# Three-engine pipeline for splitting the node table into bf16 parts, and a data-dependent trip count for the expert tile loop

A Trainium2 kernel in raw Bass, reviewed for correctness before it was run.

## The reference

~~~python
import numpy as np
import jax
import jax.numpy as jnp
def _softmax(x, axis=-1):
    return jax.nn.softmax(x, axis=axis)
def _gelu(x):
    return jax.nn.gelu(x, approximate=True)
def _silu(x):
    return jax.nn.silu(x)
def _sigmoid(x):
    return jax.nn.sigmoid(x)
def _layernorm(x, axis=-1, eps=1e-05):
    m = jnp.mean(x, axis=axis, keepdims=True)
    v = jnp.var(x, axis=axis, keepdims=True)
    return (x - m) / jnp.sqrt(v + eps)
def _scatter_add(tgt, idx, src, axis=0):
    return tgt.at[idx].add(src)
def _segment_sum(src, seg, n):
    return jax.ops.segment_sum(src, seg, n)
kernel_name = 'mk_gnn_ffn_d1_gnn_r8_9bacb8'
def setup_inputs(seed: int=0):
    np.random.seed(seed)
    _w = jnp.asarray
    def _rec_inputs():
        import jax
        import jax.numpy as jnp
        _gk = jax.random.key(seed)
        x = -0.0003713 + 1 * jax.random.normal(jax.random.fold_in(_gk, 1), (6250, 256), jnp.float32)
        src = jax.random.randint(jax.random.fold_in(_gk, 2), (200000,), 0, 6250, jnp.int32)
        dst = jnp.minimum((6250 * jax.random.uniform(jax.random.fold_in(_gk, 3), (200000,)) ** 2.0).astype(jnp.int32), 49999)
        _o = jnp.argsort(dst, stable=True)
        src = src[_o]
        dst = dst[_o]
        return (x, src, dst)
    x, src, dst = _rec_inputs()
    def _L0_gnn_setup():
        import jax, jax.numpy as jnp
        import numpy as np
        N_NODES = 6250
        def gcn_conv(x, W, b, src, dst, n_nodes):
            h = x @ W
            ones = jnp.ones(src.shape[0], dtype=h.dtype)
            deg = jax.ops.segment_sum(ones, dst, num_segments=n_nodes) + 1.0
            dinv = jax.lax.rsqrt(deg)
            norm = dinv[src] * dinv[dst]
            msg = h[src] * norm[:, None]
            agg = jax.ops.segment_sum(msg, dst, num_segments=n_nodes)
            agg = agg + h * (dinv * dinv)[:, None]
            return agg + b
        key = jax.random.key(seed)
        k1, k2, k3, k4 = jax.random.split(key, 4)
        embedding = jax.random.normal(k1, (N_NODES, 256), dtype=jnp.float32)
        edge_index = jax.random.randint(k2, (2, 100000), 0, N_NODES, dtype=jnp.int64)
        W1 = jax.random.normal(k3, (256, 64), dtype=jnp.float32) / np.sqrt(256.0)
        b1 = jnp.zeros((64,), dtype=jnp.float32)
        W2 = jax.random.normal(k4, (64, 256), dtype=jnp.float32) / np.sqrt(64.0)
        b2 = jnp.zeros((256,), dtype=jnp.float32)
        return {'embedding': embedding, 'edge_index': edge_index, 'W1': W1, 'b1': b1, 'W2': W2, 'b2': b2}
    _L0_gnn_all = _L0_gnn_setup()
    _L0_gnn_in = {k: v for k, v in _L0_gnn_all.items() if k in ('W1', 'b1', 'W2', 'b2')}
    del _L0_gnn_all
    def _L0_ffn_setup():
        import jax, jax.numpy as jnp
        import numpy as np
        B, S, D, H, E, K = (8, 1024, 256, 1024, 8, 2)
        key = jax.random.key(seed)
        ks = jax.random.split(key, 7)
        s_in = 1.0 / np.sqrt(D)
        s_hid = 1.0 / np.sqrt(H)
        return {'x': jax.random.normal(ks[0], (B, S, D), dtype=jnp.float32), 'Wg': jax.random.uniform(ks[1], (E, D), jnp.float32, -s_in, s_in), 'bg': jax.random.uniform(ks[2], (E,), jnp.float32, -s_in, s_in), 'W1': jax.random.uniform(ks[3], (E, H, D), jnp.float32, -s_in, s_in), 'b1': jax.random.uniform(ks[4], (E, H), jnp.float32, -s_in, s_in), 'W2': jax.random.uniform(ks[5], (E, D, H), jnp.float32, -s_hid, s_hid), 'b2': jax.random.uniform(ks[6], (E, D), jnp.float32, -s_hid, s_hid)}
    _L0_ffn_all = _L0_ffn_setup()
    _L0_ffn_in = {k: v for k, v in _L0_ffn_all.items() if k in ('Wg', 'bg', 'W1', 'b1', 'W2', 'b2')}
    del _L0_ffn_all
    return {'x': x, 'src': src, 'dst': dst, 'L0_gnn_W1': _L0_gnn_in['W1'], 'L0_gnn_b1': _L0_gnn_in['b1'], 'L0_gnn_W2': _L0_gnn_in['W2'], 'L0_gnn_b2': _L0_gnn_in['b2'], 'L0_ffn_Wg': _L0_ffn_in['Wg'], 'L0_ffn_bg': _L0_ffn_in['bg'], 'L0_ffn_W1': _L0_ffn_in['W1'], 'L0_ffn_b1': _L0_ffn_in['b1'], 'L0_ffn_W2': _L0_ffn_in['W2'], 'L0_ffn_b2': _L0_ffn_in['b2']}
def reference(x, src, dst, L0_gnn_W1, L0_gnn_b1, L0_gnn_W2, L0_gnn_b2, L0_ffn_Wg, L0_ffn_bg, L0_ffn_W1, L0_ffn_b1, L0_ffn_W2, L0_ffn_b2):
    import jax
    import jax.numpy as jnp
    def _L0_gnn_ref(embedding, edge_index, W1, b1, W2, b2):
        import jax, jax.numpy as jnp
        import numpy as np
        N_NODES = 6250
        def gcn_conv(x, W, b, src, dst, n_nodes):
            h = x @ W
            ones = jnp.ones(src.shape[0], dtype=h.dtype)
            deg = jax.ops.segment_sum(ones, dst, num_segments=n_nodes) + 1.0
            dinv = jax.lax.rsqrt(deg)
            norm = dinv[src] * dinv[dst]
            msg = h[src] * norm[:, None]
            agg = jax.ops.segment_sum(msg, dst, num_segments=n_nodes)
            agg = agg + h * (dinv * dinv)[:, None]
            return agg + b
        src, dst = (edge_index[0], edge_index[1])
        n = embedding.shape[0]
        h1 = jax.nn.relu(gcn_conv(embedding, W1, b1, src, dst, n))
        h2 = jax.nn.relu(gcn_conv(h1, W2, b2, src, dst, n))
        return h2
    def _L0_ffn_ref(x, Wg, bg, W1, b1, W2, b2):
        import jax, jax.numpy as jnp
        import numpy as np
        B, S, D, H, E, K = (8, 1024, 256, 1024, 8, 2)
        gate_scores = jnp.einsum('bsd,ed->bse', x, Wg) + bg
        topk_scores, topk_idx = jax.lax.top_k(gate_scores, K)
        topk_probs = jax.nn.softmax(topk_scores, axis=-1)
        combine = jnp.sum(topk_probs[..., None] * jax.nn.one_hot(topk_idx, E, dtype=x.dtype), axis=-2)
        out = jnp.zeros_like(x)
        for e in range(E):
            h = jax.nn.relu(jnp.einsum('bsd,hd->bsh', x, W1[e]) + b1[e])
            y = jnp.einsum('bsh,dh->bsd', h, W2[e]) + b2[e]
            out = out + combine[..., e:e + 1] * y
        return out
    edge_index = jnp.stack([src, dst])
    x = x + _L0_gnn_ref(_layernorm(x, axis=-1), edge_index, L0_gnn_W1, L0_gnn_b1, L0_gnn_W2, L0_gnn_b2)
    x = x + _L0_ffn_ref(_layernorm(x, axis=-1)[None], L0_ffn_Wg, L0_ffn_bg, L0_ffn_W1, L0_ffn_b1, L0_ffn_W2, L0_ffn_b2)[0]
    return x
_drawn_inputs = setup_inputs
def setup_inputs(seed=0):
    import zlib
    import numpy as np
    out = dict(_drawn_inputs(seed))
    spreads = {'L0_gnn_b1': (0.0, 0.1), 'L0_gnn_b2': (0.0, 0.1)}
    factors = {'L0_ffn_b1': 5.543, 'L0_ffn_b2': 4.371}
    for name, (base, spread) in spreads.items():
        noise = np.random.default_rng([zlib.crc32(name.encode()), seed]).standard_normal(out[name].shape)
        drawn = base * np.exp(spread * noise) if base else spread * noise
        out[name] = jnp.asarray(drawn.astype(out[name].dtype))
    for name, factor in factors.items():
        out[name] = (out[name] * factor).astype(out[name].dtype)
    return out
~~~

## The kernel before

This version passed the check below.

Parts that the change does not touch are left out, as marked.

~~~python
import concourse.bass as bass
from concourse import mybir
from contextlib import ExitStack
F32 = mybir.dt.float32
BF16 = mybir.dt.bfloat16
F16 = mybir.dt.float16
I32 = mybir.dt.int32
ALU = mybir.AluOpType
ACT = mybir.ActivationFunctionType
AX = mybir.AxisListType.X
P = 128
N, D = 6250, 256
F = 64
EDGES = 200000
NE, H = 8, 1024
DK, HB = D // P, H // P
EPS = 1e-5
CH = 125
NCH = N // CH
BC = 5
NPAIR = NCH // BC // 2
TE = 8
GE = TE * P
NCB = -(-N // P)
NCAP = NCB * P
STEPS, SA, SB = 22, 4, 5
NA, NB = STEPS * SA, STEPS * SB
NG = NA + NB
WA, WB = 32, 72
AW = NCAP + WB
KEYS = NCB * WA
PIECES = (13, 12, 12, 12)
UR = 4
TILES_A = NA * TE + UR
LO = 64
HI = NCAP // LO
UT = 4 * TE
UNITS = -(-EDGES // (UT * P))
FULL_G = EDGES // GE
TAIL_P = (EDGES - FULL_G * GE) // TE
MOST = NCAP // WA + 1
assert sum(PIECES) == NCB and max(PIECES) * WA <= 512 and KEYS <= 2048
assert NG * GE >= EDGES and GE <= 2048
TB = 7
assert NCB % TB == 0
TS = 256
NT = (2 * N + NE * (TS - 1)) // TS
NTP = NT // 2
SHIFT = TS.bit_length() - 1
ZR = 8
ZD = -(-(NT + 1) * TS // (NPAIR * P * ZR))
SLOTS = ZD * NPAIR * P * ZR
BIG = 3.0e38
assert BC * (2 * NPAIR - 1) <= UNITS <= NCH and STEPS % 2 == 0 and NCAP % LO == 0
assert NT % 2 == 0 and N == CH * NCH and NE == 2 * (NPAIR - 1) and NCH == 2 * BC * NPAIR
def gnn_moe(nc, x, src, dst, gW1, gb1, gW2, gb2, Wg, bg, eW1, eb1, eW2, eb2, out):
    table = [nc.dram_tensor(f"table{l}", (NCAP, 3 * F), BF16).ap() for l in range(2)]
    dinv_d = nc.dram_tensor("dinv_d", (NCAP,), F32).ap()
    w1t_d = nc.dram_tensor("w1t_d", (P, NE, DK * H), F32).ap()
    w2t_d = nc.dram_tensor("w2t_d", (P, NE, HB * D), F32).ap()
    x2_d = nc.dram_tensor("x2_d", (N, D), F32).ap()
    slots_x = nc.dram_tensor("slots_x", (SLOTS, D), F32).ap()
    slots_y = nc.dram_tensor("slots_y", (NT * TS, D), F32).ap()
    ctx = ExitStack()
    with ctx:
        def sb(name, shape, dt=F32):
            return ctx.enter_context(nc.sbuf_tensor(name, shape, dt))
        def sem(name):
            return ctx.enter_context(nc.semaphore(name))
        arena = sb("arena", [P, NE * (DK * H + HB * D)])
        taken = [0]
        def carve(parts, cols):
            a = arena[0:parts, taken[0]:taken[0] + cols]
            taken[0] += cols
# ... lines 75 to 91 left out
        base_f = carve(P, NG)
        base_i = carve(P, NG).bitcast(I32)
        in_win = carve(P, NA * TE).rearrange("p (g t) -> p g t", t=TE)
        zeros = carve(P, ZR * D)
        xnb = [carve(CH, BC * D).rearrange("p (c d) -> p c d", c=BC) for _ in range(2)]
        fchunk = [carve(F + 1, CH) for _ in range(2)]
        assert taken[0] <= NE * (DK * H + HB * D)
        w1t = [arena[:, i * DK * H:(i + 1) * DK * H] for i in range(2)]
        w2t = arena[:, NE * DK * H:NE * (DK * H + HB * D)]
        ones_bf = sb("ones_bf", [P, F], BF16)
        ident = sb("ident", [P, P])
        deg_few = sb("deg_few", [HI, LO])
        iota_1 = sb("iota_1", [P, KEYS], F16)
        rest = sb("rest", [P, TB * F])
        lo_s = [sb(f"lo_s{i}", [P, TE], F16) for i in range(2)]
        key_s = [sb(f"key_s{i}", [P, TE]) for i in range(2)]
        keyb_s = [sb(f"keyb_s{i}", [P, TE], F16) for i in range(2)]
        widest = sb("widest", [P, 3])
        reached = sb("reached", [P, 2, MOST])
        passes_i = sb("passes_i", [P, 1], I32)
        idx = [sb(f"idx{i}", [P, SB, TE], I32) for i in range(2)]
        gw1 = sb("gw1", [P, DK, F])
        gw2 = sb("gw2", [F + 1, D])
# ... lines 115 to 148 left out
        R = {n: scratch_of(i * NCH * NE, NCH * NE).rearrange("p (c e) -> p c e", e=NE)
# ... lines 150 to 156 left out
        prob = [sb(f"prob{i}", [P, NCH]) for i in range(2)]
        slot_i = [sb(f"slot_i{i}", [P, NCH], I32) for i in range(2)]
        below = sb("below", [P, P])
        count = sb("count", [P, NE])
        tiles_i = sb("tiles_i", [P, NE], I32)
        tiles_f = sb("tiles_f", [P, NE])
        tile_end = sb("tile_end", [P, NE])
        offset = sb("offset", [P, NE])
        tile_no = sb("tile_no", [P, NT + 1])
        expert_f = sb("expert_f", [P, NT + 1])
        expert_i = sb("expert_i", [P, NT + 1], I32)
        b1_in = sb("b1_in", [NE * HB, P])
        b1c = sb("b1c", [P, NE * HB])
        bank = [ctx.enter_context(nc.psum_tensor(f"bank{i}", [P, 512], F32)) for i in range(8)]
        consts = sem("consts")
        weights_in = sem("weights_in")
        edges_in = sem("edges_in")
        pads_set = sem("pads_set")
        zero_set = sem("zero_set")
        slots_zeroed = sem("slots_zeroed")
        tick = sem("tick")
# ... lines 178 to 182 left out
        w_used = [sem(f"w_used{k}") for k in range(2)]
        w_out = [sem(f"w_out{k}") for k in range(2)]
        span_ready = sem("span_ready")
        span_reduced = sem("span_reduced")
        passes_ready = sem("passes_ready")
        deg_hot, deg_used = sem("deg_hot"), sem("deg_used")
        deg_ready, sqrt_out, dinv_ready = sem("deg_ready"), sem("sqrt_out"), sem("dinv_ready")
        dinv_stored, dinv_in = sem("dinv_stored"), sem("dinv_in")
        scaled = sem("scaled")
        tabT, tabT_copied = sem("tabT"), sem("tabT_copied")
        tab_stored = [sem(f"tab_stored{l}") for l in range(2)]
        agg_done = sem("agg_done")
        norm = [{n: sem(f"{n}_{s}") for n in
                 ("var_ready", "std_ready", "xn_ready", "xT_ready", "xT_copied", "mm_ready", "mm_copied", "x2_ready")}
                for s in ("first", "second")]
        x_in = [[sem(f"x_in{s}{i}") for i in range(2)] for s in range(2)]
        x_free = [[sem(f"x_free{s}{i}") for i in range(2)] for s in range(2)]
        z_ready, z_used = sem("z_ready"), sem("z_used")
        x2_stored = [sem(f"x2_stored{i}") for i in range(2)]
# ... lines 202 to 225 left out
        x_blk = x.rearrange("(b c p) d -> b p c d", c=BC, p=CH)
        x2_blk = x2_d.rearrange("(b c p) d -> b p c d", c=BC, p=CH)
        out_blk = out.rearrange("(b c p) d -> b p c d", c=BC, p=CH)
        zero_rows = slots_x.rearrange("(i z p r) d -> i z p r d", i=NPAIR, z=ZD, p=P)
        sx_t = slots_x.rearrange("(t h p) d -> t p h d", h=2, p=P)
        sy_t = slots_y.rearrange("(t h p) d -> t p h d", h=2, p=P)
        comb = [[arena[0:CH, (3 * i + k) * BC * D:(3 * i + k + 1) * BC * D].rearrange("p (c d) -> p c d", c=BC)
                 for k in range(3)] for i in range(2)]
        cidx = [[sb(f"cidx{i}{k}", [P, BC], I32) for k in range(2)] for i in range(2)]
        def hold(eng, s, value):
            eng.wait_ge(s, value)
            eng.sem_inc(tick, 1)
        block = ctx.enter_context(nc.Block())
        @block.sync
        def _(sp):
            def load_x(s, r, i):
                hold(sp, x_free[s][i], r + 1)
                sp.dma_start(xb[i], x_blk[bass.ds(2 * r + i, 1)].rearrange("o p c d -> (o p) c d")).then_inc(x_in[s][i], 16)
            sp.wait_ge(pads_set, 1)
# ... lines 245 to 255 left out
            sp.wait_ge(zero_set, 1)
            with sp.Fori(0, NPAIR) as r:
                for i in range(2):
                    load_x(0, r, i)
                sp.dma_start(zero_rows[bass.ds(r, 1)].rearrange("o z p r d -> (o p) z (r d)"),
                             zeros.unsqueeze(1).to_broadcast([P, ZD, ZR * D])).then_inc(slots_zeroed, 16)
            sp.wait_ge(dinv_ready, 1)
            sp.dma_start(dinv_d.rearrange("(h l) -> h l", l=LO), deg_few[:, :]).then_inc(dinv_stored, 16)
            sp.wait_ge(dinv_stored, 16)
            sp.dma_start(dinv[:, 0:NCAP], dinv_d.rearrange("(o n) -> o n", o=1).to_broadcast([F, NCAP])).then_inc(dinv_in, 16)
            for l in range(2):
                for m in range(NCB // TB):
                    sp.wait_ge(tabT_copied, (NCB // TB) * l + m + 3)
                    b = slice(m * TB, (m + 1) * TB)
                    sp.dma_start(table[l].rearrange("(c p) f -> p c f", p=P)[:, b],
                                 parts[:, b].rearrange("p b k f -> p b (k f)")).then_inc(tab_stored[l], 16)
            for i in range(2):
                sp.sem_inc(x2_stored[i], 1)
            with sp.Fori(0, NPAIR) as r:
                for i in range(2):
                    hold(sp, x2_stored[i], 16 * r + 1)
                    load_x(1, r, i)
# ... lines 278 to 285 left out
            for k in range(2):
                sp.wait_ge(w_out[k], 16 * NE + 1)
            sp.wait_ge(slots_zeroed, 16 * NPAIR)
            sp.dma_start(w2t, w2t_d.rearrange("p e c -> p (e c)")).then_inc(wt_loaded, 16)
            sp.wait_ge(routed, 1)
            def load_weights(t, i):
                e = sp.value_load(expert_i[0:1, bass.ds(t, 1)], min_val=0, max_val=NE - 1)
                sp.dma_start(w1t[i], w1t_d[:, bass.ds(e, 1), :].rearrange("p o c -> p (o c)")).then_inc(w1_loaded[i], 16)
            def load_tokens(t, i):
                sp.dma_start(tok[i][:, :, :], sx_t[bass.ds(t, 1)].rearrange("o p h d -> (o p) h d")).then_inc(tok_in[i], 16)
            sp.wait_ge(scattered, 16 * 2 * NCH)
            load_tokens(0, 0)
            load_weights(0, 0)
            sp.dma_start(b2_b, eb2.rearrange("(o e) d -> o e d", o=1).to_broadcast([P, NE, D])).then_inc(b2_in, 16)
            with sp.Fori(0, NTP) as r:
                for i in range(2):
                    hold(sp, tokT_ready, 2 * r + i + 1)
                    load_tokens(2 * r + i + 1, 1 - i)
                    load_weights(2 * r + i + 1, 1 - i)
                    hold(sp, y_copied, 2 * r + i + 3)
                    sp.dma_start(sy_t[bass.ds(2 * r + i, 1)].rearrange("o p h d -> (o p) h d"), y[i][:, :, :]).then_inc(y_stored[i], 16)
            for i in range(2):
                sp.wait_ge(y_stored[i], 16 * NTP + 1)
            with sp.Fori(0, NPAIR) as r:
                for i in range(2):
                    hold(sp, out_stored[i], 16 * r + 1)
                    sp.dma_start(comb[i][2], x2_blk[bass.ds(2 * r + i, 1)].rearrange("o p c d -> (o p) c d")).then_inc(x2_in[i], 16)
        @block.gpsimd
        def _(pool):
            nc.gpsimd.memset(dst_i[:, FULL_G:NG, :], N)
            nc.gpsimd.memset(src_i[:, FULL_G:NG, :], 0)
            pool.drain().then_inc(pads_set, 1)
            nc.gpsimd.memset(ident[:, :], 0.0)
            nc.gpsimd.memset(below[:, :], 1.0)
# ... lines 320 to 328 left out
            nc.gpsimd.affine_select(out=below[:, :], in_=below[:, :], compare_op=ALU.is_gt, fill=0.0, base=0,
                                    pattern=[[1, P]], channel_multiplier=-1)
            pool.drain().then_inc(consts, 1)
            nc.gpsimd.memset(zeros, 0.0).then_inc(zero_set, 1)
            def load_expert(e, k):
                w, stage = ((eW1, w1_in), (eW2, w2_in))[k]
                pool.dma_start(stage, w[bass.ds(e, 1)].rearrange("o (b p) c -> p (o b) c", p=P)).then_inc(w_in[k], 16)
            for k in range(2):
                load_expert(0, k)
            with pool.Fori(1, NE) as e:
                for k in range(2):
                    hold(pool, w_used[k], e)
                    load_expert(e, k)
            pool.wait_ge(span_ready, 1)
            nc.gpsimd.partition_all_reduce(span[:, :], span_in[:, :], P, bass.bass_isa.ReduceOp.max).then_inc(span_reduced, 1)
            pool.wait_ge(passes_ready, 1)
            pool.wait_ge(edges_in, 64)
            passes = pool.value_load(passes_i[0:1, 0:1], min_val=1, max_val=MOST)
            for l in range(2):
                L = layer[l]
                pool.wait_ge(tab_stored[l], 16 * (NCB // TB))
                with pool.Fori(0, passes) as j:
                    with pool.Fori(0, STEPS // 2) as st:
                        turn = j * (STEPS // 2) + st
                        for half in range(2):
                            nc.gpsimd.tensor_copy(idx[half][:, :, :], src_i[:, bass.ds(NA + (2 * st + half) * SB, SB), :]).then_inc(L["idx_ready"], 1)
                            hold(pool, L["idx_ready"], 2 * turn + half + 1)
                            for i in range(SB):
                                n = half * SB + i
                                hold(pool, L["done_b"][n % 2], turn * SB + n // 2 + 1)
                                for t in range(TE):
                                    pool.indirect_dma_start(rows[n % 2][:, t, :, :].rearrange("p k f -> p (k f)"), None, table[l],
                                                            bass.IndirectOffsetOnAxis(ap=idx[half][:, i, t:t + 1], axis=0)).then_inc(L["gathered"][n % 2], 16)
            pool.wait_ge(agg_done, 1)
            with pool.Fori(0, NPAIR) as r:
                for i in range(2):
                    hold(pool, norm[1]["xn_ready"], 2 * r + i + 1)
                    nc.gpsimd.tensor_copy(xn[:, bass.ds((2 * r + i) * BC, BC), :], xnb[i]).then_inc(xnb_kept, 1)
            pool.wait_ge(routed, 1)
            pool.wait_ge(xnb_kept, 2 * NPAIR + 2)
            pool.wait_ge(slots_zeroed, 16 * NPAIR)
            for c in range(NCH):
                for k in range(2):
                    pool.indirect_dma_start(slots_x, bass.IndirectOffsetOnAxis(ap=slot_i[k][0:CH, c:c + 1], axis=0),
                                            xn[:, c, :], None).then_inc(scattered, 16)
            for i in range(2):
                pool.wait_ge(y_stored[i], 16 * NTP + 1)
            with pool.Fori(0, NPAIR) as r:
                for i in range(2):
                    hold(pool, out_stored[i], 16 * r + 1)
                    for k in range(2):
                        nc.gpsimd.tensor_copy(cidx[i][k][0:CH, :], slot_i[k][0:CH, bass.ds((2 * r + i) * BC, BC)]).then_inc(cidx_ready[i], 1)
                    hold(pool, cidx_ready[i], 2 * r + 2)
                    for c in range(BC):
                        for k in range(2):
                            pool.indirect_dma_start(comb[i][k][:, c, :], None, slots_y,
                                                    bass.IndirectOffsetOnAxis(ap=cidx[i][k][0:CH, c:c + 1], axis=0)).then_inc(y_gathered[i], 16)
        @block.vector
        def _(dve):
            V = nc.vector
            def layer_norm(s, i, r, dest):
# ... lines 390 to 395 left out
                dve.drain()
                V.tensor_scalar(var[:, :], mv[:, :, 1], EPS, None, ALU.add).then_inc(q["var_ready"], 1)
                hold(dve, q["std_ready"], 2 * r + i + 1)
                V.reciprocal(rstd[:, :], std[:, :])
# ... lines 400 to 434 left out
            dve.wait_ge(deg_used, UNITS + 2)
            V.tensor_scalar(deg_few[:, :], bank[6][0:HI, 0:LO], 1.0, None, ALU.add).then_inc(deg_ready, 1)
            dve.wait_ge(sqrt_out, 1)
            V.reciprocal(deg_few[:, :], deg_few[:, :])
# ... lines 439 to 484 left out
            def window_keys():
                V.scalar_tensor_tensor(key, dst_f, 1.0, base_f[:, :].unsqueeze(2).to_broadcast([P, NG, TE]), ALU.add, ALU.subtract)
                dve.drain()
            def pair_keys():
                k = key[:, 0:NA, :]
                V.tensor_scalar(in_win, k, float(WA), None, ALU.is_le)
                dve.drain()
                V.scalar_tensor_tensor(in_win, k, 1.0, in_win, ALU.is_ge, ALU.mult)
                V.tensor_tensor(k, k, src_hi, ALU.add)
                dve.drain()
                V.tensor_tensor(k, k, in_win, ALU.mult)
                dve.drain()
            def scale_and_split(l):
                if l == 0:
                    dve.sem_inc(tabT_copied, 2)
                for b in range(NCB // TB + 1):
                    if b < NCB // TB:
                        c = slice(b * TB * P, min((b + 1) * TB * P, N))
                        V.tensor_tensor(feat[0:F, c], feat[0:F, c], dinv[:, c], ALU.mult)
                        if l:
                            dve.drain()
                            V.tensor_scalar(feat[0:F, c], feat[0:F, c], gb1c[:, :], 0.0, ALU.add, ALU.max)
                            dve.drain()
                            V.tensor_tensor(feat[0:F, c], feat[0:F, c], dinv[:, c], ALU.mult)
                        dve.drain().then_inc(scaled, 1)
                    if b:
                        m = b - 1
                        dve.wait_ge(tabT, (NCB // TB) * l + m + 1)
                        turned = bank[2 + m % 2][:, 0:TB * F].rearrange("p (b f) -> p b f", f=F)
                        mine = parts[:, m * TB:(m + 1) * TB]
                        left = rest[:, :].rearrange("p (b f) -> p b f", f=F)
                        V.tensor_copy(mine[:, :, 0, :], turned)
                        dve.drain()
                        V.tensor_tensor(left, turned, mine[:, :, 0, :], ALU.subtract)
                        dve.drain()
                        V.tensor_copy(mine[:, :, 1, :], left)
                        dve.drain()
                        V.tensor_tensor(mine[:, :, 2, :], left, mine[:, :, 1, :], ALU.subtract)
                        dve.drain().then_inc(tabT_copied, 1)
            def stage_keys(dest, source, g):
                V.tensor_copy(dest[:, :], source[:, bass.ds(g, 1), :].rearrange("p o t -> p (o t)"))
            def one_hot(out, keys, width):
                return V.tensor_tensor(out, keys[:, :].unsqueeze(2).to_broadcast([P, TE, width]),
                                       iota_1[:, 0:width].unsqueeze(1).to_broadcast([P, TE, width]), ALU.is_equal)
            def aggregate(l):
                L = layer[l]
                dve.sem_inc(L["acc_b"], 2)
                dve.sem_inc(L["summed"], 1)
                first_windows()
                with dve.Fori(0, passes) as j:
                    window_keys()
                    pair_keys()
# ... lines 537 to 540 left out
                    for t in range(UR):
                        dve.wait_ge(L["used_a"], j * TILES_A + t + 1)
                        V.tensor_scalar(hot_key[t], iota_1[:, :], key_s[0][:, t:t + 1], None, ALU.is_equal).then_inc(L["hot_a"], 1)
                    with dve.Fori(0, STEPS // 2) as st:
                        turn = j * (STEPS // 2) + st
                        def hot_a(i, tiles):
# ... lines 547 to 551 left out
                            for t in tiles:
                                dve.wait_ge(L["used_a"], st * (2 * SA * TE) + j * TILES_A + i * TE + t + 1)
                                V.tensor_scalar(hot_key[t % UR], iota_1[:, :], key_s[i % 2][:, t:t + 1], None, ALU.is_equal).then_inc(L["hot_a"], 1)
                        def hot_dst(i):
                            stage_keys(keyb_s[i % 2], key, NA + 2 * SB * st + i)
                            dve.drain()
                            one_hot(hot_b[i % 2], keyb_s[i % 2], WB).then_inc(L["hot_b"], 1)
                        def add_b(i):
                            b = dve.value_load(base_i[0:1, bass.ds(NA + 2 * SB * st + i, 1)], min_val=0, max_val=NCAP)
                            hold(dve, L["done_b"][i % 2], turn * SB + i // 2 + 2)
                            dve.drain()
                            V.tensor_tensor(feat[0:F, bass.ds(b, WB)], feat[0:F, bass.ds(b, WB)], bank[i % 2][0:F, 0:WB], ALU.add).then_inc(L["acc_b"], 1)
                        def add_a(half):
                            starts = [dve.value_load(base_i[0:1, bass.ds(2 * SA * st + half * SA + i, 1)], min_val=0, max_val=NCAP)
# ... lines 566 to 584 left out
            for k in range(2):
                dve.wait_ge(w_out[k], 16 * NE + 1)
            dve.wait_ge(dinv_in, 16)
            dve.wait_ge(norm[0]["mm_copied"], NCH)
            for l in range(2):
                V.memset(feat[0:F, N:AW], 0.0)
                if l:
                    dve.wait_ge(tab_stored[0], 16 * (NCB // TB))
                scale_and_split(l)
                aggregate(l)
# ... lines 595 to 601 left out
            with dve.Fori(0, NPAIR) as r:
                for i in range(2):
# ... lines 604 to 606 left out
                    for c in range(BC):
                        n = BC * i + c
                        hold(dve, z_ready, 2 * BC * r + n + 3)
                        V.scalar_tensor_tensor(xb[i][:, c, :], bank[4 + n % 2][0:CH, 0:D], 0.0, xb[i][:, c, :],
                                               ALU.max, ALU.add).then_inc(z_used, 1)
                    dve.drain().then_inc(norm[1]["x2_ready"], 1)
                    layer_norm(1, i, r, lambda c: xnb[i][:, c, :])
                    dve.sem_inc(x_free[1][i], 1)
            dve.wait_ge(norm[1]["mm_copied"], NCH)
            Q = slice(0, CH)
# ... lines 617 to 651 left out
            dve.drain()
            V.tensor_scalar(tiles_f[:, :], count[:, :], float(TS - 1), None, ALU.add)
            dve.drain()
            V.tensor_copy(tiles_i[:, :], tiles_f[:, :])
            dve.drain()
            V.tensor_scalar(tiles_i[:, :], tiles_i[:, :], SHIFT, None, ALU.arith_shift_right)
            dve.drain()
            V.tensor_copy(tiles_f[:, :], tiles_i[:, :])
            dve.drain()
            V.tensor_tensor_scan(tile_end[:, :], ones_s[:, 0:NE], tiles_f[:, :], 0.0, ALU.mult, ALU.add)
            V.tensor_tensor(offset[:, :], count[:, :], run[:, :, NCH - 1], ALU.subtract)
            dve.drain()
            V.tensor_tensor(tiles_f[:, :], tile_end[:, :], tiles_f[:, :], ALU.subtract)
            V.tensor_tensor(run[:, :, :], run[:, :, :], sums[:, :, :], ALU.subtract)
            dve.drain()
            V.scalar_tensor_tensor(offset[:, :], tiles_f[:, :], float(TS), offset[:, :], ALU.mult, ALU.add)
            dve.drain()
            V.tensor_tensor(run[:, :, :], run[:, :, :], offset[:, :].unsqueeze(2).to_broadcast([P, NE, NCH]), ALU.add)
            dve.drain()
            V.tensor_tensor(slot[Q], run[Q, :, :].rearrange("p e c -> p c e"),
                            bank[7][Q, 0:NCH * NE].rearrange("p (c e) -> p c e", e=NE), ALU.add)
            V.tensor_tensor(passed[:, :, :], tile_no[:, :].unsqueeze(2).to_broadcast([P, NT + 1, NE]),
                            tile_end[:, :].unsqueeze(1).to_broadcast([P, NT + 1, NE]), ALU.is_ge)
            dve.drain()
            V.tensor_reduce(expert_f[:, :], passed[:, :, :], AX, ALU.add)
            dve.drain()
            V.tensor_scalar(expert_i[:, :], expert_f[:, :], float(NE - 1), None, ALU.min)
            for k, mine in enumerate(("first", "second")):
                V.tensor_tensor(a[Q], slot[Q], R[mine][Q], ALU.mult)
                dve.drain()
                V.tensor_reduce(pick[Q, :], a[Q], AX, ALU.add)
                dve.drain()
                V.tensor_copy(slot_i[k][Q, :], pick[Q, :])
                dve.drain()
            dve.drain().then_inc(routed, 1)
            dve.wait_ge(b2_in, 16)
            dve.sem_inc(y_copied, 2)
            for i in range(2):
                dve.sem_inc(y_stored[i], 1)
            with dve.Fori(0, NTP) as r:
                for i in range(2):
                    e = dve.value_load(expert_i[0:1, bass.ds(2 * r + i, 1)], min_val=0, max_val=NE - 1)
                    hold(dve, y_stored[i], 16 * r + 1)
                    hold(dve, y_ready, 2 * r + i + 1)
                    V.tensor_tensor(y[i][:, :, :], bank[6 + i][:, :].rearrange("p (h d) -> p h d", h=2),
                                    b2_b[:, bass.ds(e, 1), :].to_broadcast([P, 2, D]), ALU.add)
                    dve.drain().then_inc(y_copied, 1)
            for i in range(2):
                dve.sem_inc(out_stored[i], 1)
            with dve.Fori(0, NPAIR) as r:
                for i in range(2):
                    hold(dve, x2_in[i], 16 * r + 16)
# ... lines 704 to 712 left out
        def _(act):
            A = nc.scalar
# ... lines 715 to 721 left out
            def turned_out(s, b, i, dest, between):
                q = norm[s]
                for c in range(BC + 1):
                    n = BC * i + c
                    if c < BC:
                        hold(act, q["xT_ready"], BC * b + c + 1)
                        A.copy(xT[n % 2][:, :, :].rearrange("p k c -> p (k c)"), bank[n % 2][:, 0:DK * CH]).then_inc(q["xT_copied"], 1)
                    if c:
                        hold(act, q["mm_ready"], BC * b + c)
# ... lines 731 to 733 left out
            def h_out(s, n):
                A.copy(feat[0:F, bass.ds(n * CH, CH)], bank[2 + s][0:F, 0:CH]).then_inc(norm[0]["mm_copied"], 1)
            def logit_out(s, n):
                A.copy(logit[:, bass.ds(n, 1), :].rearrange("p o e -> p (o e)"), bank[2 + s][0:CH, 0:NE]).then_inc(norm[1]["mm_copied"], 1)
            def first_block(b, i, between=True):
                turned_out(0, b, i, h_out, between)
                act.drain().then_inc(x_free[0][i], 1)
            def weights_out(e):
                for k, (stage, dram) in enumerate(((w1_out, w1t_d), (w2_out, w2t_d))):
                    hold(act, w_out[k], 16 * e + 1)
                    for n in range(4):
                        hold(act, w_T, 8 * e + 4 * k + n + 1)
                        A.copy(stage[:, n * 512:(n + 1) * 512], bank[4 + n % 2][:, :]).then_inc(w_evac, 1)
                    act.drain()
                    act.dma_start(dram[:, bass.ds(e, 1), :].rearrange("p o c -> p (o c)"), stage).then_inc(w_out[k], 16)
            act.sem_inc(w_evac, 2)
            for k in range(2):
                act.sem_inc(w_out[k], 1)
            std_out(0, 0)
            with act.Fori(0, NPAIR - 1) as r:
                for i in range(2):
                    first_block(2 * r + i, i)
                    weights_out(2 * r + i)
            first_block(2 * NPAIR - 2, 0)
            first_block(2 * NPAIR - 1, 1, between=False)
            act.wait_ge(deg_ready, 1)
            A.activation(deg_few[:, :], deg_few[:, :], ACT.Sqrt).then_inc(sqrt_out, 1)
            def counts_out(l):
                L = layer[l]
                act.sem_inc(L["evac"], len(PIECES))
                for k in range(2):
                    act.wait_ge(w_out[k], 16 * NE + 1)
                with act.Fori(0, act_passes) as j:
                    with act.Fori(0, STEPS) as st:
                        for i in range(SA):
                            b = 0
                            for k, nb in enumerate(PIECES):
                                hold(act, L["counted"], ((j * STEPS + st) * SA + i) * len(PIECES) + k + 1)
                                A.copy(counts[:, b:b + nb, i, :], bank[2 + k][:, 0:nb * WA].rearrange("p (b w) -> p b w", w=WA)).then_inc(L["evac"], 1)
                                b += nb
            act.wait_ge(passes_ready, 1)
            act_passes = act.value_load(passes_i[0:1, 0:1], min_val=1, max_val=MOST)
            counts_out(0)
            counts_out(1)
            act.wait_ge(agg_done, 1)
            act.sem_inc(z_ready, 2)
            def feat_out(b, i):
                for c in range(BC):
                    hold(act, z_ready, BC * b + c + 1)
                    A.copy(fchunk[(BC * i + c) % 2], feat[:, bass.ds((BC * b + c) * CH, CH)]).then_inc(f_copied, 1)
            def second_block(b, i, between=True):
                if between:
                    feat_out(b + 1, 1 - i)
# ... lines 787 to 789 left out
            std_out(1, 0)
            with act.Fori(0, NPAIR - 1) as r:
                for i in range(2):
                    second_block(2 * r + i, i)
            second_block(2 * NPAIR - 2, 0)
            second_block(2 * NPAIR - 1, 1, between=False)
            act.wait_ge(sel_ready, 1)
            A.activation(prob[1][0:CH, :], pick[0:CH, :], ACT.Exp).then_inc(exp_out, 1)
            act.wait_ge(tokT_ready, 1)
            A.copy(tokT[0][:, :, :].rearrange("p k t -> p (k t)"), bank[0][:, :]).then_inc(tokT_copied, 1)
            with act.Fori(0, NTP) as r:
                for i in range(2):
                    e = act.value_load(expert_i[0:1, bass.ds(2 * r + i, 1)], min_val=0, max_val=NE - 1)
                    for b in range(HB):
                        if b % 2 == 0:
                            hold(act, hid_ready, (2 * r + i) * (HB // 2) + b // 2 + 1)
                        A.activation(hid[:, b, :], bank[2 + b // 2][:, (b % 2) * TS:(b % 2 + 1) * TS], ACT.Relu,
                                     bias=b1c[:, bass.ds(e * HB + b, 1)]).then_inc(hid_copied, 1)
                    hold(act, tokT_ready, 2 * r + i + 2)
                    A.copy(tokT[1 - i][:, :, :].rearrange("p k t -> p (k t)"), bank[1 - i][:, :]).then_inc(tokT_copied, 1)
            with act.Fori(0, NPAIR) as r:
                for i in range(2):
                    hold(act, combined, 2 * r + i + 1)
# ... lines 813 to 816 left out
        def _(pe):
            T = nc.tensor
# ... lines 819 to 824 left out
            pe.wait_ge(small_copied, 1)
            def turn_block(s, b, i, source, product, beside=lambda c: None):
                q = norm[s]
                hold(pe, q["xn_ready"], b + 1)
# ... lines 829 to 866 left out
            T.matmul(bank[6][0:HI, 0:LO], zeros.bitcast(BF16)[:, 0:HI], ones_bf[:, 0:LO], start=True, stop=False)
            with pe.Fori(0, NPAIR - 1) as r:
                for i in range(2):
                    turn_block(0, 2 * r + i, i, xb, h_product, lambda c: count_degrees(2 * r + i, i, c))
                    turn_weights(2 * r + i)
            for i in range(2):
                b = 2 * NPAIR - 2 + i
                turn_block(0, b, i, xb, h_product, lambda c: count_degrees(b, i, c, BC * b + c == UNITS - 1) if BC * b + c < UNITS else None)
            pe.wait_ge(w_evac, 8 * NE + 2)
            pe.wait_ge(norm[0]["mm_copied"], NCH)
            pe.wait_ge(passes_ready, 1)
            passes = pe.value_load(passes_i[0:1, 0:1], min_val=1, max_val=MOST)
            def table_turn(l):
                for b in range(NCB // TB):
                    pe.wait_ge(scaled, (NCB // TB) * l + b + 1)
                    pe.wait_ge(tabT_copied, (NCB // TB) * l + b + 1)
                    for c in range(TB):
                        last = T.transpose(bank[2 + b % 2][:, c * F:(c + 1) * F],
                                           feat[0:F, (TB * b + c) * P:(TB * b + c + 1) * P], ident[0:F, 0:F])
                    last.then_inc(tabT, 1)
                pe.wait_ge(tabT_copied, (NCB // TB) * (l + 1) + 2)
            def aggregate(l):
                L = layer[l]
                pe.sem_inc(L["used_a"], UR)
                for i in range(2):
                    pe.sem_inc(L["done_b"][i], 1)
                with pe.Fori(0, passes) as j:
                    with pe.Fori(0, STEPS // 2) as st:
                        turn = j * (STEPS // 2) + st
                        def count_a(i):
# ... lines 897 to 966 left out
            def turn_tokens(i):
                for h in range(2):
                    for k in range(DK):
                        last = T.transpose(bank[i][:, k * TS + h * P:k * TS + (h + 1) * P], tok[i][:, h, k * P:(k + 1) * P], ident[:, :])
                last.then_inc(tokT_ready, 1)
            pe.wait_ge(routed, 1)
            pe.wait_ge(wt_loaded, 16)
            pe.wait_ge(tok_in[0], 16)
            turn_tokens(0)
            with pe.Fori(0, NTP) as r:
                for i in range(2):
                    e = pe.value_load(expert_i[0:1, bass.ds(2 * r + i, 1)], min_val=0, max_val=NE - 1)
                    hold(pe, tokT_copied, 2 * r + i + 1)
                    hold(pe, w1_loaded[i], 16 * r + 16)
                    for b in range(HB):
                        for k in range(DK):
                            last = T.matmul(bank[2 + b // 2][:, (b % 2) * TS:(b % 2 + 1) * TS],
                                            w1t[i][:, k * H + b * P:k * H + (b + 1) * P], tokT[i][:, k, :],
                                            start=k == 0, stop=k == DK - 1)
# ... lines 986 to 997 left out
_INS = ['x', 'src', 'dst', 'L0_gnn_W1', 'L0_gnn_b1', 'L0_gnn_W2', 'L0_gnn_b2', 'L0_ffn_Wg', 'L0_ffn_bg',
        'L0_ffn_W1', 'L0_ffn_b1', 'L0_ffn_W2', 'L0_ffn_b2']
def kernel(**inputs):
# ... lines 1001 to 1006 left out
    for name in _INS:
        a = np.ascontiguousarray(inputs[name])
        arrays[f"in_{name}"] = a
        args.append(nc.dram_tensor(f"in_{name}", a.shape, mb.dt.from_np(a.dtype), kind="ExternalInput").ap())
    o = nc.dram_tensor("out_x", (N, D), mb.dt.float32, kind="ExternalOutput").ap()
# ... lines 1012 to 1015 left out
~~~

## The change

The split of each scaled feature block into three bf16 parts ran entirely on VectorE, with a drain after every step. The new version gives the two rounding copies to ScalarE and keeps the two subtractions on VectorE. It double-buffers the remainder `rest`, so blocks overlap across TensorE, ScalarE and VectorE. The expert loop now runs only as many tile pairs as the routing filled, read from `pairs_i`, instead of the worst case `NTP`.

~~~diff
--- before.py
+++ after.py
@@ -101,9 +101,9 @@
         ones_bf = sb("ones_bf", [P, F], BF16)
         ident = sb("ident", [P, P])
         deg_few = sb("deg_few", [HI, LO])
         iota_1 = sb("iota_1", [P, KEYS], F16)
-        rest = sb("rest", [P, TB * F])
+        rest = [sb(f"rest{i}", [P, TB * F]).rearrange("p (b f) -> p b f", f=F) for i in range(2)]
         lo_s = [sb(f"lo_s{i}", [P, TE], F16) for i in range(2)]
         key_s = [sb(f"key_s{i}", [P, TE]) for i in range(2)]
         keyb_s = [sb(f"keyb_s{i}", [P, TE], F16) for i in range(2)]
         widest = sb("widest", [P, 3])
@@ -164,8 +164,9 @@
         offset = sb("offset", [P, NE])
         tile_no = sb("tile_no", [P, NT + 1])
         expert_f = sb("expert_f", [P, NT + 1])
         expert_i = sb("expert_i", [P, NT + 1], I32)
+        pairs_i = sb("pairs_i", [P, 1], I32)
         b1_in = sb("b1_in", [NE * HB, P])
         b1c = sb("b1c", [P, NE * HB])
         bank = [ctx.enter_context(nc.psum_tensor(f"bank{i}", [P, 512], F32)) for i in range(8)]
         consts = sem("consts")
@@ -188,9 +189,10 @@
         deg_hot, deg_used = sem("deg_hot"), sem("deg_used")
         deg_ready, sqrt_out, dinv_ready = sem("deg_ready"), sem("sqrt_out"), sem("dinv_ready")
         dinv_stored, dinv_in = sem("dinv_stored"), sem("dinv_in")
         scaled = sem("scaled")
-        tabT, tabT_copied = sem("tabT"), sem("tabT_copied")
+        tabT, tabT_read, split = sem("tabT"), sem("tabT_read"), sem("split")
+        high_ready, left_ready, mid_ready = sem("high_ready"), sem("left_ready"), sem("mid_ready")
         tab_stored = [sem(f"tab_stored{l}") for l in range(2)]
         agg_done = sem("agg_done")
         norm = [{n: sem(f"{n}_{s}") for n in
                  ("var_ready", "std_ready", "xn_ready", "xT_ready", "xT_copied", "mm_ready", "mm_copied", "x2_ready")}
@@ -231,8 +233,10 @@
         sy_t = slots_y.rearrange("(t h p) d -> t p h d", h=2, p=P)
         comb = [[arena[0:CH, (3 * i + k) * BC * D:(3 * i + k + 1) * BC * D].rearrange("p (c d) -> p c d", c=BC)
                  for k in range(3)] for i in range(2)]
         cidx = [[sb(f"cidx{i}{k}", [P, BC], I32) for k in range(2)] for i in range(2)]
+        def turned(m):
+            return bank[2 + m % 2][:, 0:TB * F].rearrange("p (b f) -> p b f", f=F)
         def hold(eng, s, value):
             eng.wait_ge(s, value)
             eng.sem_inc(tick, 1)
         block = ctx.enter_context(nc.Block())
@@ -264,9 +268,9 @@
             sp.wait_ge(dinv_stored, 16)
             sp.dma_start(dinv[:, 0:NCAP], dinv_d.rearrange("(o n) -> o n", o=1).to_broadcast([F, NCAP])).then_inc(dinv_in, 16)
             for l in range(2):
                 for m in range(NCB // TB):
-                    sp.wait_ge(tabT_copied, (NCB // TB) * l + m + 3)
+                    sp.wait_ge(split, (NCB // TB) * l + m + 1)
                     b = slice(m * TB, (m + 1) * TB)
                     sp.dma_start(table[l].rearrange("(c p) f -> p c f", p=P)[:, b],
                                  parts[:, b].rearrange("p b k f -> p b (k f)")).then_inc(tab_stored[l], 16)
             for i in range(2):
@@ -296,17 +300,18 @@
             sp.wait_ge(scattered, 16 * 2 * NCH)
             load_tokens(0, 0)
             load_weights(0, 0)
             sp.dma_start(b2_b, eb2.rearrange("(o e) d -> o e d", o=1).to_broadcast([P, NE, D])).then_inc(b2_in, 16)
-            with sp.Fori(0, NTP) as r:
+            sp_pairs = sp.value_load(pairs_i[0:1, 0:1], min_val=1, max_val=NTP)
+            with sp.Fori(0, sp_pairs) as r:
                 for i in range(2):
                     hold(sp, tokT_ready, 2 * r + i + 1)
                     load_tokens(2 * r + i + 1, 1 - i)
                     load_weights(2 * r + i + 1, 1 - i)
                     hold(sp, y_copied, 2 * r + i + 3)
                     sp.dma_start(sy_t[bass.ds(2 * r + i, 1)].rearrange("o p h d -> (o p) h d"), y[i][:, :, :]).then_inc(y_stored[i], 16)
             for i in range(2):
-                sp.wait_ge(y_stored[i], 16 * NTP + 1)
+                hold(sp, y_stored[i], 16 * sp_pairs + 1)
             with sp.Fori(0, NPAIR) as r:
                 for i in range(2):
                     hold(sp, out_stored[i], 16 * r + 1)
                     sp.dma_start(comb[i][2], x2_blk[bass.ds(2 * r + i, 1)].rearrange("o p c d -> (o p) c d")).then_inc(x2_in[i], 16)
@@ -370,10 +375,11 @@
             for c in range(NCH):
                 for k in range(2):
                     pool.indirect_dma_start(slots_x, bass.IndirectOffsetOnAxis(ap=slot_i[k][0:CH, c:c + 1], axis=0),
                                             xn[:, c, :], None).then_inc(scattered, 16)
+            pool_pairs = pool.value_load(pairs_i[0:1, 0:1], min_val=1, max_val=NTP)
             for i in range(2):
-                pool.wait_ge(y_stored[i], 16 * NTP + 1)
+                hold(pool, y_stored[i], 16 * pool_pairs + 1)
             with pool.Fori(0, NPAIR) as r:
                 for i in range(2):
                     hold(pool, out_stored[i], 16 * r + 1)
                     for k in range(2):
@@ -494,34 +500,32 @@
                 dve.drain()
                 V.tensor_tensor(k, k, in_win, ALU.mult)
                 dve.drain()
             def scale_and_split(l):
+                S = NCB // TB
                 if l == 0:
-                    dve.sem_inc(tabT_copied, 2)
-                for b in range(NCB // TB + 1):
-                    if b < NCB // TB:
+                    dve.sem_inc(tabT_read, 2)
+                for b in range(S + 2):
+                    if b < S:
                         c = slice(b * TB * P, min((b + 1) * TB * P, N))
                         V.tensor_tensor(feat[0:F, c], feat[0:F, c], dinv[:, c], ALU.mult)
                         if l:
                             dve.drain()
                             V.tensor_scalar(feat[0:F, c], feat[0:F, c], gb1c[:, :], 0.0, ALU.add, ALU.max)
                             dve.drain()
                             V.tensor_tensor(feat[0:F, c], feat[0:F, c], dinv[:, c], ALU.mult)
                         dve.drain().then_inc(scaled, 1)
-                    if b:
+                    if 1 <= b <= S:
                         m = b - 1
-                        dve.wait_ge(tabT, (NCB // TB) * l + m + 1)
-                        turned = bank[2 + m % 2][:, 0:TB * F].rearrange("p (b f) -> p b f", f=F)
-                        mine = parts[:, m * TB:(m + 1) * TB]
-                        left = rest[:, :].rearrange("p (b f) -> p b f", f=F)
-                        V.tensor_copy(mine[:, :, 0, :], turned)
-                        dve.drain()
-                        V.tensor_tensor(left, turned, mine[:, :, 0, :], ALU.subtract)
-                        dve.drain()
-                        V.tensor_copy(mine[:, :, 1, :], left)
-                        dve.drain()
-                        V.tensor_tensor(mine[:, :, 2, :], left, mine[:, :, 1, :], ALU.subtract)
-                        dve.drain().then_inc(tabT_copied, 1)
+                        dve.wait_ge(high_ready, S * l + m + 1)
+                        V.tensor_tensor(rest[m % 2], turned(m), parts[:, m * TB:(m + 1) * TB, 0, :], ALU.subtract)
+                        dve.drain().then_inc(left_ready, 1)
+                        dve.sem_inc(tabT_read, 1)
+                    if b >= 2:
+                        m = b - 2
+                        dve.wait_ge(mid_ready, S * l + m + 1)
+                        V.tensor_tensor(parts[:, m * TB:(m + 1) * TB, 2, :], rest[m % 2],
+                                        parts[:, m * TB:(m + 1) * TB, 1, :], ALU.subtract).then_inc(split, 1)
             def stage_keys(dest, source, g):
                 V.tensor_copy(dest[:, :], source[:, bass.ds(g, 1), :].rearrange("p o t -> p (o t)"))
             def one_hot(out, keys, width):
                 return V.tensor_tensor(out, keys[:, :].unsqueeze(2).to_broadcast([P, TE, width]),
@@ -662,9 +666,13 @@
             V.tensor_tensor(offset[:, :], count[:, :], run[:, :, NCH - 1], ALU.subtract)
             dve.drain()
             V.tensor_tensor(tiles_f[:, :], tile_end[:, :], tiles_f[:, :], ALU.subtract)
             V.tensor_tensor(run[:, :, :], run[:, :, :], sums[:, :, :], ALU.subtract)
-            dve.drain()
+            V.tensor_scalar(widest[:, 0:1], tile_end[:, NE - 1:NE], 1.0, None, ALU.add)
+            dve.drain()
+            V.tensor_copy(pairs_i[:, :], widest[:, 0:1])
+            dve.drain()
+            V.tensor_scalar(pairs_i[:, :], pairs_i[:, :], 1, None, ALU.arith_shift_right)
             V.scalar_tensor_tensor(offset[:, :], tiles_f[:, :], float(TS), offset[:, :], ALU.mult, ALU.add)
             dve.drain()
             V.tensor_tensor(run[:, :, :], run[:, :, :], offset[:, :].unsqueeze(2).to_broadcast([P, NE, NCH]), ALU.add)
             dve.drain()
@@ -687,9 +695,10 @@
             dve.wait_ge(b2_in, 16)
             dve.sem_inc(y_copied, 2)
             for i in range(2):
                 dve.sem_inc(y_stored[i], 1)
-            with dve.Fori(0, NTP) as r:
+            dve_pairs = dve.value_load(pairs_i[0:1, 0:1], min_val=1, max_val=NTP)
+            with dve.Fori(0, dve_pairs) as r:
                 for i in range(2):
                     e = dve.value_load(expert_i[0:1, bass.ds(2 * r + i, 1)], min_val=0, max_val=NE - 1)
                     hold(dve, y_stored[i], 16 * r + 1)
                     hold(dve, y_ready, 2 * r + i + 1)
@@ -757,13 +766,23 @@
             first_block(2 * NPAIR - 2, 0)
             first_block(2 * NPAIR - 1, 1, between=False)
             act.wait_ge(deg_ready, 1)
             A.activation(deg_few[:, :], deg_few[:, :], ACT.Sqrt).then_inc(sqrt_out, 1)
+            for k in range(2):
+                act.wait_ge(w_out[k], 16 * NE + 1)
+            def split_out(l):
+                S = NCB // TB
+                for b in range(S + 1):
+                    if b < S:
+                        act.wait_ge(tabT, S * l + b + 1)
+                        A.copy(parts[:, b * TB:(b + 1) * TB, 0, :], turned(b)).then_inc(high_ready, 1)
+                    if b:
+                        m = b - 1
+                        act.wait_ge(left_ready, S * l + m + 1)
+                        A.copy(parts[:, m * TB:(m + 1) * TB, 1, :], rest[m % 2]).then_inc(mid_ready, 1)
             def counts_out(l):
                 L = layer[l]
                 act.sem_inc(L["evac"], len(PIECES))
-                for k in range(2):
-                    act.wait_ge(w_out[k], 16 * NE + 1)
                 with act.Fori(0, act_passes) as j:
                     with act.Fori(0, STEPS) as st:
                         for i in range(SA):
                             b = 0
@@ -772,10 +791,11 @@
                                 A.copy(counts[:, b:b + nb, i, :], bank[2 + k][:, 0:nb * WA].rearrange("p (b w) -> p b w", w=WA)).then_inc(L["evac"], 1)
                                 b += nb
             act.wait_ge(passes_ready, 1)
             act_passes = act.value_load(passes_i[0:1, 0:1], min_val=1, max_val=MOST)
-            counts_out(0)
-            counts_out(1)
+            for l in range(2):
+                split_out(l)
+                counts_out(l)
             act.wait_ge(agg_done, 1)
             act.sem_inc(z_ready, 2)
             def feat_out(b, i):
                 for c in range(BC):
@@ -796,9 +816,10 @@
             act.wait_ge(sel_ready, 1)
             A.activation(prob[1][0:CH, :], pick[0:CH, :], ACT.Exp).then_inc(exp_out, 1)
             act.wait_ge(tokT_ready, 1)
             A.copy(tokT[0][:, :, :].rearrange("p k t -> p (k t)"), bank[0][:, :]).then_inc(tokT_copied, 1)
-            with act.Fori(0, NTP) as r:
+            act_pairs = act.value_load(pairs_i[0:1, 0:1], min_val=1, max_val=NTP)
+            with act.Fori(0, act_pairs) as r:
                 for i in range(2):
                     e = act.value_load(expert_i[0:1, bass.ds(2 * r + i, 1)], min_val=0, max_val=NE - 1)
                     for b in range(HB):
                         if b % 2 == 0:
@@ -878,14 +899,14 @@
             passes = pe.value_load(passes_i[0:1, 0:1], min_val=1, max_val=MOST)
             def table_turn(l):
                 for b in range(NCB // TB):
                     pe.wait_ge(scaled, (NCB // TB) * l + b + 1)
-                    pe.wait_ge(tabT_copied, (NCB // TB) * l + b + 1)
+                    pe.wait_ge(tabT_read, (NCB // TB) * l + b + 1)
                     for c in range(TB):
                         last = T.transpose(bank[2 + b % 2][:, c * F:(c + 1) * F],
                                            feat[0:F, (TB * b + c) * P:(TB * b + c + 1) * P], ident[0:F, 0:F])
                     last.then_inc(tabT, 1)
-                pe.wait_ge(tabT_copied, (NCB // TB) * (l + 1) + 2)
+                pe.wait_ge(split, (NCB // TB) * (l + 1))
             def aggregate(l):
                 L = layer[l]
                 pe.sem_inc(L["used_a"], UR)
                 for i in range(2):
@@ -972,9 +993,10 @@
             pe.wait_ge(routed, 1)
             pe.wait_ge(wt_loaded, 16)
             pe.wait_ge(tok_in[0], 16)
             turn_tokens(0)
-            with pe.Fori(0, NTP) as r:
+            pe_pairs = pe.value_load(pairs_i[0:1, 0:1], min_val=1, max_val=NTP)
+            with pe.Fori(0, pe_pairs) as r:
                 for i in range(2):
                     e = pe.value_load(expert_i[0:1, bass.ds(2 * r + i, 1)], min_val=0, max_val=NE - 1)
                     hold(pe, tokT_copied, 2 * r + i + 1)
                     hold(pe, w1_loaded[i], 16 * r + 16)
~~~

## The check

The check is the build for the chip, then a run in the instruction-level simulator with its race detector on. The run must end, and the outputs must be finite and agree with the reference within bounds. The ways it can end:

A. it passes
B. a data race: two accesses to the same memory (SBUF, PSUM or DRAM) that nothing orders, a PSUM bank conflict among them
C. a semaphore race: a wait that different increments can meet, or an increment or clear that is not ordered with a wait and can change what the wait sees
D. deadlock or hang: instructions wait on each other for ever, whether the build finds the cycle, the simulator stops, or the run times out
E. NaN or inf turns up in an output or on the way
F. wrong values: finite, but they differ from the reference by more than the check allows
G. a read of memory that was never written or still holds another tile's data, or an access out of bounds
H. the build refuses the kernel: no space, an operand or instruction that the hardware rules do not allow, or a check of the builder such as low-precision accumulation
I. the chip stops the program with an error

## The review, before the run

Sizes: `NCB` = 49, `TB` = 7, so S = 7 blocks per layer. `NT` = 14540 // 256 = 56 and `NTP` = 28.

**Banks 2 and 3.** TensorE writes block b after `pe.wait_ge(tabT_read, (NCB // TB) * l + b + 1)`. VectorE seeds 2 and adds 1 after draining the subtraction that reads `turned(m)`. Block 2 needs 3, so block 0's VectorE read is over. That read waited for `high_ready`, so ScalarE's read of the same bank is over too. When VectorE reads block m, ScalarE can at most read block m+1, in the other bank; block m+2 needs a transpose that itself waits for VectorE. In layer 1, block 0 needs only 8 of the 9 already present. The closing `pe.wait_ge(split, (NCB // TB) * (l + 1))` has already covered every layer 0 read.

**`tabT_read` increment.** It is a separate `dve.sem_inc` and comes right after `dve.drain()`. The PSUM page of the Trainium skill warns about increments on trailing sequencer instructions, but the drain in between closes this.

**`rest`.** The subtraction for block m overwrites the buffer of block m-2. One iteration earlier VectorE waited for `mid_ready` of m-2, so ScalarE has read it. VectorE's own last read is earlier in program order. From b=6 to b=7 no drain separates that read from the overwrite. This is write-after-read on one in-order engine. The passing kernel already does the same in `pair_keys`, where `in_win` is computed from `k` and `k` is then overwritten. The read of `rest` written one iteration earlier does follow a drain.

**`parts`.** ScalarE writes parts 0 and 1 and VectorE writes part 2. `split` follows `mid_ready`, which follows the high copy, so SP's store sees all three. For layer 1, VectorE waits for `tab_stored[0]` before `scaled`. ScalarE inherits that through `tabT`. The staging waits on `w_out` now precede the first ScalarE write.

**Counts and cycles.** `high_ready`, `left_ready`, `mid_ready` and `split` each gain 7 per layer, and every wait is S*l + m + 1. VectorE at step b waits for the high copy of b-1 and the mid copy of b-2. Both need `scaled` up to b, `tabT_read` up to b and `left_ready` up to b-1, already posted. ScalarE's last step needs `left_ready` 7, posted at b=7, and b=8 finishes block 6. No cycle was found. `evac` is seeded after `split_out(l)`, and TensorE needs it only after `table_turn(l)`.

**Trip count.** Total tiles lie between 49 and 56, so `pairs_i` lies between 25 and 28, inside `max_val=NTP`. SP, VectorE, ScalarE and TensorE all use it. Pool and SP wait for 16 * pairs + 1 on `y_stored`, which is one seed plus 16 per trip. Every routed slot is below 2 * pairs * 256, so no unwritten row of `slots_y` is gathered. The extra prefetch reaches tile 56 at most. `expert_i` has 57 columns, and `slots_x` holds 60 zeroed tiles.

**`pairs_i`.** Drains separate its three steps. Reuse of `widest` comes after aggregation. The integer shift has the same form as the one on `tiles_i`. Each reader is ordered behind `routed`, ScalarE through `tokT_ready`.

**Prefetch into `w1t[0]`.** The last prefetch overlaps `comb` and has no explicit wait. The same prefetch with the same following store exists in the passing version, so the change adds nothing here.

**Numerics.** Each remainder is computed against the stored bf16 value, so the three parts still sum to the fp32 input. ScalarE reads PSUM and writes bf16 to SBUF, which is allowed.

**Least trust.** The builder side is the weakest point: `.rearrange` called directly on the tensor from `sb`, about 1.8 KiB more SBUF per partition, and the bounds it infers for `2 * r + i + 1` when the loop end is a register. The language notes show `tensor.rearrange`, and `max_val=NTP` gives a tight bound, so these should hold. Unshown TensorE lines could hold a fixed count, but nothing suggests one.

Chances: A 80%, B 5%, C 2%, D 3%, E 0.5%, F 2%, G 1%, H 6%, I 0.5%.

Forecast: A.

## The result

The version failed with a data race.

~~~text
RaceCondition: Single-core race (core 0)
WRITE(rest0) without proper synchronization with prior op READ(rest0) which is DVE instruction #313, but this WRITE is only synchronized with DVE instructions through #312.
Prior Instruction I-1975 : DVE TensorTensor wait:S[mid_ready]>=5 out=[dt.bfloat16@room_set+20096:[[25600, 128], [192, 7], [1, 64]]] in=[dt.float32@rest0_set:[[448, 128], [1, 448]], dt.bfloat16@room_set+20032:[[25600, 128], [192, 7], [1, 64]]] op=AluOpType.subtract  update:S[split]++1
Current Instruction I-1977 : DVE TensorTensor wait:S[high_ready]>=7 out=[dt.float32@rest0_set:[[448, 128], [1, 448]]] in=[dt.float32@bank2_set:[[512, 128], [1, 448]], dt.bfloat16@room_set+22656:[[25600, 128], [192, 7], [1, 64]]] op=AluOpType.subtract 
~~~

## The repair

A later version passed the same check. Against the failing version:

~~~diff
--- before.py
+++ after.py
@@ -518,19 +518,20 @@
                         m = b - 1
                         dve.wait_ge(high_ready, S * l + m + 1)
                         V.tensor_tensor(rest[m % 2], turned(m), parts[:, m * TB:(m + 1) * TB, 0, :], ALU.subtract)
                         dve.drain().then_inc(left_ready, 1)
                         dve.sem_inc(tabT_read, 1)
                     if b >= 2:
                         m = b - 2
                         dve.wait_ge(mid_ready, S * l + m + 1)
                         V.tensor_tensor(parts[:, m * TB:(m + 1) * TB, 2, :], rest[m % 2],
-                                        parts[:, m * TB:(m + 1) * TB, 1, :], ALU.subtract).then_inc(split, 1)
+                                        parts[:, m * TB:(m + 1) * TB, 1, :], ALU.subtract)
+                        dve.drain().then_inc(split, 1)
             def stage_keys(dest, source, g):
                 V.tensor_copy(dest[:, :], source[:, bass.ds(g, 1), :].rearrange("p o t -> p (o t)"))
             def one_hot(out, keys, width):
                 return V.tensor_tensor(out, keys[:, :].unsqueeze(2).to_broadcast([P, TE, width]),
                                        iota_1[:, 0:width].unsqueeze(1).to_broadcast([P, TE, width]), ALU.is_equal)
             def aggregate(l):
                 L = layer[l]
                 dve.sem_inc(L["acc_b"], 2)
                 dve.sem_inc(L["summed"], 1)
~~~

## Why

**The fault.** The read and the later overwrite of `rest[0]` are both VectorE instructions, and at one step of `scale_and_split` no drain or semaphore wait orders them. With S = 7, the loop `for b in range(S + 2)` runs b = 0 to 8.

- At each b from 1 to 7 the first subtraction writes `rest[(b-1) % 2]`.
- At each b from 2 to 8 the second subtraction reads `rest[(b-2) % 2]`.
- So the buffer read at step b-1 (block b-3) is overwritten at step b (block b-1).

For b up to 6, `dve.drain().then_inc(scaled, 1)` sits between the two. That drain is inside `if b < S:`, so at b = 7 it is gone. The read at b = 6 ends in `.then_inc(split, 1)` with no drain, and the next datapath operation on VectorE is the write at b = 7.

**The message fits.** The prior instruction waits for `mid_ready` >= 5, which is layer 0, m = 4, b = 6. The current one waits for `high_ready` >= 7, which is m = 6, b = 7. Both use `rest[0]`, and block 6 uses bank 2. The `parts` offsets agree: part 1 of block 4 is at 20032, so its part 0 is at 19968, and two blocks of 7 × 192 further is 22656, as printed.

**No cross-engine wait closes the gap.** `high_ready` 7 comes from ScalarE's copy of block 6, which waits for `tabT` 7.

- TensorE's block 6 needs `tabT_read` >= 7, which is the seed of 2 plus five increments. The fifth is posted at VectorE step b = 5.
- It also needs `scaled` 7, posted at b = 6 but before the read.
- ScalarE makes the copy after the mid copy of block 4, which depends on `left_ready` 5, from b = 5.

None of these follows the read at b = 6. The read's own signal, `split`, is waited for only by SP and by TensorE after its loop. Hence the write is synchronised only through an instruction before the read.

Layer 1 has the same gap, at `mid_ready` 12 and `high_ready` 14. The run stopped before it.

**The repair.** It adds `dve.drain().then_inc(split, 1)` after the second subtraction, so the read at b = 6 has finished before the write at b = 7 issues. This is real ordering, not a way round the check. The version before the change also ended every block with a drain.

Only the drain at b = 6 of each layer is needed against this race. Moving the `split` increment from the subtraction to the drain leaves its count at 7 per layer and does nothing for the race. Keeping the increment on the subtraction and adding a bare drain should serve equally (not run).

**Not settled.** `pair_keys` reads `k` in `V.scalar_tensor_tensor(in_win, k, ...)` and overwrites it in the next line with no drain, and it is in both versions that passed. What lets the check accept that pair and refuse this one is not shown. There the two instructions are adjacent and the writer also reads `k`. Here the writer has its own semaphore wait and does not read `rest[0]`. Whether either difference matters is open.

## On a chip

Nothing shown establishes harm on a chip. The Trainium skill's VectorE page measures stale data only for a read after a write on the same engine, not for a write after a read; its PSUM page describes VectorE's queue as strictly first-in, first-out. The VectorE page also says the built-in pipeline flush is no data-visibility fence, so safety is not proven either.

## The review in hindsight

The review found the exact place and dismissed it: "From b=6 to b=7 no drain separates that read from the overwrite. This is write-after-read on one in-order engine." It then relied on a precedent: "The passing kernel already does the same in `pair_keys`". It named the cause, gave B 5% and forecast A.

The unchecked assumption was that one accepted pair shows the detector exempts every write after a read on VectorE. The pairs differ visibly: the line in `pair_keys` updates `k` in place directly after the read, while this one only writes `rest`, behind its own wait.

Stronger evidence lay in the diff. The old block reused a single `rest` and ended with `dve.drain().then_inc(tabT_copied, 1)`. The new one removed that drain and was left, between the read and the next step's overwrite, with the `scaled` drain, which `if b < S` switches off at exactly the step named.

The checks of the banks, the semaphore counts and the trip count stand: the repaired version changed none of them and passed.

## What to carry to other kernels

When drains are thinned out to pipeline a loop, list for each reused buffer the drain or wait between its last read and its next write, even when both are on VectorE. Check the epilogue trips separately: a drain inside a condition such as `if b < S` may be the only one protecting the buffer. A semaphore increment on the reading instruction orders nothing for its own engine unless a later wait there depends on it. One accepted same-engine pair elsewhere in a kernel does not show that the race detector accepts every such pair.
